# A change to a kernel

A Trainium2 kernel in Tile for eight cores. Each change is traced through the code before it is run; then its result is given, and at the end why.

## The inputs

From the reference program:

~~~python
kernel_name = 'mk_adj_ffn_d1_adj_r2_20ecc3'
~~~

The reference program's inputs, by name, type and shape, before any split over the cores:

~~~text
x: bfloat16 [128, 128, 128]
adj: bfloat16 [128, 128, 128]
L0_gnn_e_weight: bfloat16 [128, 128]
L0_gnn_Wx: bfloat16 [128, 128]
L0_gnn_Wh: bfloat16 [128, 128]
L0_gnn_b: bfloat16 [128]
L0_ffn_gate_w: bfloat16 [128, 16]
L0_ffn_gate_b: bfloat16 [16]
L0_ffn_w1: bfloat16 [16, 128, 256]
L0_ffn_b1: bfloat16 [16, 256]
L0_ffn_w2: bfloat16 [16, 256, 128]
L0_ffn_b2: bfloat16 [16, 128]
L0_ffn_gamma: bfloat16 [128]
L0_ffn_beta: bfloat16 [128]
~~~

## The kernel

This version passes the check below.

~~~python
import contextlib
from concourse import mybir, masks
import concourse.bass as bass
BF = mybir.dt.bfloat16
F32 = mybir.dt.float32
ALU = mybir.AluOpType
ACTF = mybir.ActivationFunctionType
ENG = mybir.EngineType
NB = 16
L = 128
D = 128
NE = 16
S = 8
NCH = L // S
SP_ = 32
NA = 10
NXP = 5
NSEM = 16
def input_shard_spec():
    cores = ("core_a", "core_b", "hbm")
    return {"x": (cores, None, None), "adj": (cores, None, None)}
def kernel(tc, ins, outs):
    nc = tc.nc
    x, adj = ins["x"], ins["adj"]
    out = outs[0]
    st = contextlib.ExitStack()
    with st:
        st.enter_context(tc.manual_schedule())
        cst = st.enter_context(tc.tile_pool(name="cst", bufs=1))
        wk = st.enter_context(tc.tile_pool(name="wk", bufs=3))
        big = st.enter_context(tc.tile_pool(name="big", bufs=3))
        hp = st.enter_context(tc.tile_pool(name="hp", bufs=5))
        dr = st.enter_context(tc.tile_pool(name="dr", bufs=3, space=bass.MemoryType.DRAM))
        ppx = st.enter_context(tc.tile_pool(name="ppx", bufs=2, space=bass.MemoryType.PSUM))
        ppz = st.enter_context(tc.tile_pool(name="ppz", bufs=3, space=bass.MemoryType.PSUM))
        ppo = st.enter_context(tc.tile_pool(name="ppo", bufs=1, space=bass.MemoryType.PSUM))
        ppt = st.enter_context(tc.tile_pool(name="ppt", bufs=2, space=bass.MemoryType.PSUM))
        x_l = cst.tile([128, NB, D], BF, name="x_l")
        g_l = cst.tile([128, NB, L], BF, name="g_l")
        ew = cst.tile([128, 128], BF, name="ew")
        wx = cst.tile([128, 128], BF, name="wx")
        wh = cst.tile([128, 128], BF, name="wh")
        bvec = cst.tile([128, 1], BF, name="bvec")
        gw = cst.tile([128, NE], BF, name="gw")
        b2 = cst.tile([128, D], BF, name="b2")
        gam = cst.tile([128, D], BF, name="gam")
        bet = cst.tile([128, D], BF, name="bet")
        gbt = cst.tile([128, NE], BF, name="gbt")
        w1 = cst.tile([128, NE, 256], BF, name="w1")
        w1a = cst.tile([128, NE, 256], BF, name="w1a")
        x_t = cst.tile([128, NCH, D], BF, name="x_t")
        w2 = cst.tile([128, NE, 2, D], BF, name="w2")
        def ld_x(c):
            def f():
                nc.sync.dma_start(out=x_t[:, c, :], in_=x[:, c * S:(c + 1) * S, :].rearrange("b t d -> b (t d)"))
            return f
        for q in range(4):
            bs = slice(q * 4, q * 4 + 4)
            nc.sync.dma_start(out=x_l[:, bs, :], in_=x[bs].rearrange("b l d -> l b d"))
            nc.sync.dma_start(out=g_l[:, bs, :], in_=adj[bs].rearrange("b l d -> l b d"))
        nc.scalar.dma_start(out=ew[:], in_=ins["L0_gnn_e_weight"][:, :])
        nc.scalar.dma_start(out=wx[:], in_=ins["L0_gnn_Wx"][:, :])
        warm = cst.tile([128, 1], F32, name="warm")
        nc.vector.memset(warm[:], 0.0)
        nc.scalar.activation(warm[:], warm[:], ACTF.Tanh)
        nc.sync.dma_start(out=bvec[:], in_=ins["L0_gnn_b"][:].rearrange("(p o) -> p o", o=1))
        nc.sync.dma_start(out=wh[:], in_=ins["L0_gnn_Wh"][:, :])
        nc.sync.dma_start(out=gw[:], in_=ins["L0_ffn_gate_w"][:, :])
        for c in range(4):
            ld_x(c)()
        nc.sync.dma_start(out=w1[:], in_=ins["L0_ffn_w1"].rearrange("e h f -> h e f"))
        nc.sync.dma_start(out=w1a[127:128, :, :], in_=ins["L0_ffn_b1"].rearrange("(o e) f -> o e f", o=1))
        nc.sync.dma_start(out=gbt[:], in_=ins["L0_ffn_gate_b"][:].partition_broadcast(128))
        nc.sync.dma_start(out=bet[:], in_=ins["L0_ffn_beta"][:].partition_broadcast(128))
        nc.sync.dma_start(out=w2[:], in_=ins["L0_ffn_w2"].rearrange("e (a p) h -> p e a h", p=128))
        nc.vector.memset(b2[:], 0.0)
        nc.sync.dma_start(out=b2[0:NE, :], in_=ins["L0_ffn_b2"][:, :])
        nc.sync.dma_start(out=gam[:], in_=ins["L0_ffn_gamma"][:].partition_broadcast(128))
        idf = cst.tile([128, 128], F32, name="idf")
        masks.make_identity(nc, idf[:])
        half = cst.tile([128, 4], F32, name="half")
        nc.gpsimd.memset(half[:], 0.5)
        nhalf = cst.tile([128, 1], F32, name="nhalf")
        nc.gpsimd.memset(nhalf[:], -0.5)
        h0 = cst.tile([128, NB], BF, name="h0")
        nc.vector.memset(h0[:], 0.0)
        ones = cst.tile([128, 512], BF, name="ones")
        nc.vector.memset(ones[:], 1.0)
        Gp = [cst.tile([128, 128], BF, name=f"Gp{i}") for i in range(2)]
        xa = [cst.tile([128, 128], BF, name=f"xa{i}") for i in range(2)]
        for i in range(2):
            nc.vector.memset(Gp[i][:], 0.0)
            nc.vector.memset(xa[i][:], 1.0)
        cmat = cst.tile([128, 128], BF, name="cmat")
        nc.vector.tensor_scalar(cmat[:], idf[:], 1.0 / 128, None, ALU.subtract)
        idb = cst.tile([128, 128], BF, name="idb")
        nc.vector.tensor_copy(idb[:], idf[:])
        amat = cst.tile([128, 128], BF, name="amat")
        nc.gpsimd.affine_select(out=amat[:], in_=idb[:], compare_op=ALU.is_ge, fill=-1.0, base=126,
                                pattern=[[0, 128]], channel_multiplier=-1)
        rmat = cst.tile([128, 128], BF, name="rmat")
        nc.vector.tensor_copy(rmat[:], idb[:])
        nc.vector.memset(rmat[:, 127:128], -1.0)
        nc.gpsimd.affine_select(out=rmat[:], in_=rmat[:], compare_op=ALU.is_ge, fill=0.0, base=126,
                                pattern=[[0, 128]], channel_multiplier=-1)
        bdiag = cst.tile([128, 128], BF, name="bdiag")
        igh = cst.tile([128, 128 + NE], BF, name="igh")
        nc.vector.tensor_copy(igh[:, 0:128], idf[:])
        gl = cst.tile([128, NE], BF, name="gl")
        W = cst.tile([128, 128], BF, name="W")
        xT = cst.tile([128, NCH, 128], BF, name="xT")
        P_sb = cst.tile([128, L, NB], BF, name="P_sb")
        def rsq(o, v):
            nc.gpsimd.tensor_scalar(o, v, 1e-5, None, ALU.add)
            nc.gpsimd.tensor_tensor(o, o, nhalf[:], ALU.pow)
        pst = {}
        def fuse_w():
            p_e = ppt.tile([128, 128], F32, name="pt", tag="pt")
            nc.tensor.matmul(p_e[:], lhsT=ew[:], rhs=cmat[:], start=True, stop=True)
            ewT = cst.tile([128, 128], BF, name="ewT")
            nc.scalar.copy(ewT[:], p_e[:])
            p_w = ppt.tile([128, 128], F32, name="pt", tag="pt")
            nc.tensor.matmul(p_w[:], lhsT=ewT[:], rhs=wx[:], start=True, stop=True)
            nc.scalar.copy(W[:], p_w[:])
        def prep_stats(q):
            mv = wk.tile([128, 4, 2], F32, name="mv", bufs=4)
            sums = wk.tile([128, 4], F32, name="sums", bufs=4)
            rs = wk.tile([128, 4], F32, name="rs", bufs=4)
            pst[q] = mv, sums, rs
            stt = wk.tile([128, 4, 6], F32, name="stt", bufs=4)
            for j in range(4):
                nc.vector.bn_stats(stt[:, j, :], x_l[:, q * 4 + j, :])
            for j in range(4):
                nc.vector.bn_aggr(mv[:, j, :], stt[:, j, :])
            nc.gpsimd.tensor_scalar(rs[:], mv[:, :, 1], 1e-5, None, ALU.add)
            nc.gpsimd.tensor_tensor(rs[:], rs[:], half[:], ALU.pow)
            for j in range(4):
                junk = wk.tile([128, L], BF, name="junk")
                nc.scalar.activation(junk[:], g_l[:, q * 4 + j, :], ACTF.Copy, accum_out=sums[:, j:j + 1])
        def prep_agg(q):
            bs = slice(q * 4, q * 4 + 4)
            mv, sums, rs = pst[q]
            ri = wk.tile([128, 4], F32, name="ri", bufs=4)
            nc.vector.scalar_tensor_tensor(ri[:], sums[:], 1e-7, rs[:], ALU.max, ALU.mult)
            rr = wk.tile([128, 4], F32, name="rr", bufs=4)
            nc.vector.reciprocal(rr[:], ri[:])
            pz = ppz.tile([128, 4, 128], F32, name="pz", tag="pz")
            xs = wk.tile([128, 4, D], BF, name="xs", bufs=4)
            nc.vector.tensor_tensor(xs[:], x_l[:, bs, :], rr[:].unsqueeze(2).to_broadcast([128, 4, D]), ALU.mult)
            for j in range(4):
                nc.tensor.matmul(pz[:, j, :], lhsT=xs[:, j, :], rhs=g_l[:, q * 4 + j, :], start=True, stop=True)
            if q < 3:
                nc.scalar.copy(P_sb[:, :, bs], pz[:].rearrange("p b m -> p m b"))
            else:
                nc.scalar.copy(P_sb[:, 0:SP_, bs], pz[:, :, 0:SP_].rearrange("p b m -> p m b"))
                nc.vector.tensor_copy(P_sb[:, SP_:, bs], pz[:, :, SP_:].rearrange("p b m -> p m b"))
        yT = {}
        psx = {}
        def scan_bias(k):
            def f():
                p = ppx.tile([128, SP_, NB], F32, name="px", tag="px")
                psx[k] = p
                nc.tensor.matmul(p[:], lhsT=bdiag[:], rhs=ones[:], start=True, stop=False, skip_group_check=True)
            return f
        def scan_pre(k, lo=0, hi=SP_):
            def f():
                nc.tensor.matmul(psx[k][:, lo:hi, :], lhsT=W[:], rhs=P_sb[:, k * SP_ + lo:k * SP_ + hi, :],
                                 start=False, stop=False, skip_group_check=True)
            return f
        prep_stats(0)
        prep_stats(1)
        fuse_w()
        prep_agg(0)
        prep_stats(2)
        prep_agg(1)
        prep_stats(3)
        nc.vector.tensor_scalar(bdiag[:], idf[:], bvec[:, 0:1], None, ALU.mult)
        scan_bias(0)()
        prep_agg(2)
        prep_agg(3)
        units = []
        def add(key, fn):
            units.append((key, len(units), fn))
        def aug_gate():
            p = ppt.tile([128, NE], F32, name="pt", tag="pt")
            nc.tensor.matmul(p[:], lhsT=cmat[:], rhs=gw[:], start=True, stop=True)
            nc.vector.tensor_copy(igh[:, 128:], p[:])
            nc.vector.tensor_tensor(gl[:], p[:], igh[:, 128:], ALU.subtract)
        def aug_w1(e):
            def f():
                p = ppz.tile([128, 256], F32, name="pz", tag="pz")
                nc.tensor.matmul(p[:], lhsT=amat[:], rhs=w1[:, e, :], start=True, stop=True)
                nc.vector.tensor_copy(w1a[0:127, e, :], p[0:127, :])
            return f
        def tr_x(c):
            def f():
                p = ppt.tile([128, 128], BF, name="pt", tag="pt")
                nc.tensor.transpose(p[:], x_t[:, c, :], idb[:])
                nc.vector.tensor_copy(xT[:, c, :], p[:])
            return f
        def scan_step(t):
            def f():
                c, tl = divmod(t, S)
                if tl == 0:
                    yT[c] = big.tile([128, NB, S], BF, name="yT", bufs=5)
                if t == 0:
                    hprev = h0[:]
                else:
                    pc, ptl = divmod(t - 1, S)
                    hprev = yT[pc][:, :, ptl]
                ps = psx[t // SP_][:, t % SP_, :]
                nc.tensor.matmul(ps, lhsT=wh[:], rhs=hprev, start=False, stop=True, skip_group_check=True)
            return f
        def scan_act(t):
            def f():
                c, tl = divmod(t, S)
                nc.scalar.activation(yT[c][:, :, tl], psx[t // SP_][:, t % SP_, :], ACTF.Tanh)
            return f
        ev = [dr.tile([8, 128, D], BF, name=f"ev{c}", bufs=1) for c in range(NCH)]
        osb = [cst.tile([128, D], BF, name=f"osb{c}") for c in range(NCH)]
        env = {c: {} for c in range(NCH)}
        po_all = ppo.tile([128, 2, D], F32, name="po")
        cc = st.enter_context(tc.collective(replica_groups=[list(range(8))],
                                            shared_outs=[e[:] for e in ev], sems=NSEM))
        def stage_a(c, ab):
            e_ = env[c]
            def a0():
                p = ppt.tile([128, 128 + NE], F32, name="pt", tag="pt")
                yf = yT[c][:].rearrange("p b t -> p (b t)")
                pg = p[:, 128:]
                nc.tensor.matmul(p[:], lhsT=yf, rhs=igh[:], start=True, stop=False, skip_group_check=True)
                nc.tensor.matmul(pg, lhsT=yf, rhs=gl[:], start=False, stop=False, skip_group_check=True)
                nc.tensor.matmul(pg, lhsT=xT[:, c, :], rhs=igh[:, 128:], start=False, stop=False, skip_group_check=True)
                nc.tensor.matmul(pg, lhsT=xT[:, c, :], rhs=gl[:], start=False, stop=True, skip_group_check=True)
                e_["p"] = p
            def a1():
                x1 = e_["x1"] = wk.tile([128, D], F32, name="x1", bufs=3)
                nc.vector.tensor_tensor(x1[:], e_["p"][:, 0:128], x_t[:, c, :], ALU.add)
            def a2():
                stt = e_["st"] = wk.tile([128, 6], F32, name="st1")
                nc.vector.bn_stats(stt[:], e_["x1"][:])
            def a3():
                mv = e_["mv"] = wk.tile([128, 2], F32, name="mv1")
                nc.vector.bn_aggr(mv[:], e_["st"][:])
            def a4():
                r = e_["r"] = wk.tile([128, 1], F32, name="r1")
                rsq(r[:], e_["mv"][:, 1:2])
            def a4b():
                e_["x1b"] = wk.tile([128, D], F32, name="x1b", bufs=6)
                nc.gpsimd.tensor_tensor(e_["x1b"][:], e_["x1"][:], bet[:], ALU.add)
            def a5():
                lg = e_["lg"] = wk.tile([128, NE], F32, name="lg")
                nc.vector.scalar_tensor_tensor(lg[:], e_["p"][:, 128:], e_["r"][:, 0:1], gbt[:], ALU.mult, ALU.add)
            def a6():
                mx = e_["mx"] = wk.tile([128, 8], F32, name="mx")
                nc.vector.max(mx[:], e_["lg"][:])
            def a7():
                nc.vector.tensor_scalar(xa[c % 2][:, 0:127], e_["x1"][:, 0:127], e_["mv"][:, 0:1], e_["r"][:, 0:1],
                                        ALU.subtract, ALU.mult)
            def a8():
                ctr = e_["ctr"] = wk.tile([128, 1], F32, name="ctr")
                mx = e_["mx"]
                nc.vector.tensor_scalar(ctr[:], mx[:, 0:1], mx[:, 1:2], -0.5, ALU.add, ALU.mult)
            def a9():
                msk = e_["msk"] = wk.tile([128, NE], F32, name="msk")
                nc.vector.tensor_scalar(msk[:], e_["lg"][:], e_["mx"][:, 1:2], 0.5, ALU.is_ge, ALU.mult)
            def a10():
                th = e_["th"] = wk.tile([128, NE], F32, name="th")
                nc.scalar.activation(th[:], e_["lg"][:], ACTF.Tanh, bias=e_["ctr"][:, 0:1])
            def a11():
                nc.vector.scalar_tensor_tensor(Gp[c % 2][:, 0:NE], e_["th"][:], 1.0, e_["msk"][:], ALU.add, ALU.mult)
            def a12():
                p2 = ppt.tile([128, 128], BF, name="pt", tag="pt")
                nc.tensor.transpose(p2[:], xa[c % 2][:], idb[:])
                e_["p2"] = p2
            def a13():
                e_["xaT"] = big.tile([128, 128], BF, name="xaT", bufs=5)
                nc.scalar.copy(e_["xaT"][:], e_["p2"][:])
            def a14():
                p = ppt.tile([128, 128], BF, name="pt", tag="pt")
                nc.tensor.transpose(p[:], Gp[c % 2][:], idb[:])
                e_["p3"] = p
            def a15():
                e_["GT"] = big.tile([128, 128], BF, name="GT", bufs=5)
                nc.scalar.copy(e_["GT"][:], e_["p3"][:])
            def a16():
                wbc = e_["wbc"] = big.tile([128, NE, 128], BF, name="wbc", bufs=3)
                scr = dr.tile([NE, 128], BF, name="scr")
                nc.sync.dma_start(out=scr[:], in_=e_["GT"][0:NE, :])
                nc.sync.dma_start(out=wbc[:].rearrange("p e t -> p (e t)"),
                                  in_=scr[:].rearrange("e t -> (e t)").partition_broadcast(128))
            loose = (0.05, 0.5, 0.9, 1.3, 1.5, 2.3, 3.4, 3.7, 3.75, 4.1, 4.15, 4.4, 4.9, 5.3, 5.5, 6.4, 6.8, 7.0)
            fast = ((0.05, a0), (0.4, a1), (0.65, a2), (0.95, a3), (1.15, a4), (1.9, a4b), (2.1, a5), (2.35, a6),
                         (2.4, a7), (2.7, a8), (2.75, a9), (2.95, a10), (2.9, a12), (3.2, a13), (3.4, a11),
                         (3.6, a14), (3.8, a15), (4.1, a16))
            for (d, f), dl in zip(fast, loose):
                add(ab + (d if c < 2 else dl), f)
        def XS(c, i):
            def f():
                if i == 0:
                    env[c]["xs"] = big.tile([128, NA, 128], BF, name="xse", bufs=3)
                n = NA - NXP
                en, a, b = ((nc.vector, 0, n), (nc.gpsimd, n, n + 2), (nc.gpsimd, n + 2, NA))[i]
                en.tensor_tensor(env[c]["xs"][:, a:b, :], env[c]["wbc"][:, a:b, :],
                                 env[c]["xaT"][:].unsqueeze(1).to_broadcast([128, b - a, 128]), ALU.mult)
            return f
        ga = []
        for i in range(0, NA, 2):
            ga.append(("A", [(i, 0), (i, 1), (i + 1, 0), (i + 1, 1)]))
        d0 = NA
        gd = [("D", [(d0 + k, 0) for k in range(4)]), ("D", [(d0 + k, 1) for k in range(4)]),
              ("D", [(d0 + 4, 0), (d0 + 5, 0), (d0 + 4, 1), (d0 + 5, 1)])]
        groups = [gd[0], ga[0], gd[1], ga[1], ga[2], gd[2], ga[3], ga[4]]
        def Z(c, g, k):
            def f():
                kind, blk = groups[g]
                e_ = env[c]
                if k == 0:
                    e_["pz", g] = ppz.tile([128, 4, 128], F32, name="pz", tag="pz")
                    e_["h", g] = hp.tile([128, 4, 128], BF, name="h")
                pz, h = e_["pz", g], e_["h", g]
                lo, hi = 2 * k, 2 * k + 2
                for j in range(lo, hi):
                    e, f_ = blk[j]
                    rhs = e_["xaT"][:] if kind == "D" else e_["xs"][:, e, :]
                    nc.tensor.matmul(pz[:, j, :], lhsT=w1a[:, e, f_ * 128:(f_ + 1) * 128], rhs=rhs,
                                     start=True, stop=True)
            return f
        def RELU(c, g, k):
            def f():
                kind, blk = groups[g]
                e_ = env[c]
                pz, h = e_["pz", g], e_["h", g]
                e0 = blk[0][0]
                if kind == "A":
                    nc.scalar.activation(h[:, 2 * k:2 * k + 2, :], pz[:, 2 * k:2 * k + 2, :], ACTF.Relu)
                elif blk[0][1] != blk[3][1]:
                    nc.vector.scalar_tensor_tensor(h[:, 2 * k:2 * k + 2, :], pz[:, 2 * k:2 * k + 2, :], 0.0,
                                                   e_["wbc"][:, e0:e0 + 2, :], ALU.max, ALU.mult)
                elif k == 0:
                    nc.vector.scalar_tensor_tensor(h[:], pz[:], 0.0, e_["wbc"][:, e0:e0 + 4, :], ALU.max, ALU.mult)
            return f
        def M2(c, g, k):
            def f():
                kind, blk = groups[g]
                e_ = env[c]
                po = po_all[:, c % 2, :]
                if g == 0 and k == 0:
                    nc.tensor.matmul(po, lhsT=e_["GT"][:], rhs=b2[:], start=True, stop=False, skip_group_check=True)
                    nc.tensor.matmul(po, lhsT=e_["xaT"][:], rhs=rmat[:], start=False, stop=False,
                                     skip_group_check=True)
                h = e_["h", g]
                for j in (2 * k, 2 * k + 1):
                    e, f_ = blk[j]
                    nc.tensor.matmul(po, lhsT=h[:, j, :], rhs=w2[:, e, f_, :],
                                     start=False, stop=(g == 7 and j == 3), skip_group_check=True)
            return f
        def stage_o(c, lb):
            e_ = env[c]
            def l0():
                y2 = e_["y2"] = wk.tile([128, D], F32, name="y2")
                nc.scalar.copy(y2[:], po_all[:, c % 2, :])
            def l1():
                stt = e_["st2"] = wk.tile([128, 6], F32, name="st2")
                nc.vector.bn_stats(stt[:], e_["y2"][:])
            def l2():
                mv = e_["mv2"] = wk.tile([128, 2], F32, name="mv2")
                nc.vector.bn_aggr(mv[:], e_["st2"][:])
            def l3():
                r = e_["r2"] = wk.tile([128, 1], F32, name="r2")
                rsq(r[:], e_["mv2"][:, 1:2])
            def l4():
                o1 = e_["o1"] = wk.tile([128, D], F32, name="o1")
                nc.vector.scalar_tensor_tensor(o1[:], e_["y2"][:], e_["mv2"][:, 0:1], gam[:],
                                               ALU.subtract, ALU.mult)
            def l5():
                nc.vector.scalar_tensor_tensor(osb[c][:], e_["o1"][:], e_["r2"][:, 0:1], e_["x1b"][:],
                                               ALU.mult, ALU.add)
            for d, f in ((0, l0), (0.3, l1), (0.7, l2), (0.9, l3), (1.3, l4), (2.6, l5), (3.0, SEND(c)),
                         (8.0, STORE(c))):
                add(lb + d, f)
        pend = {}
        def SEND(c):
            def f():
                k = c * NSEM // NCH
                pend[k] = pend.get(k, 0) + cc.remote_dma_broadcast_einops(
                    ev[c][:], osb[c][:], remote_sem=cc.sems[k], repeat="R p f -> S R p f")
                if c == NCH - 1 or (c + 1) * NSEM // NCH != k:
                    cc.wait_inc(cc.sems[k], pend[k], acquire=[ev[d][:] for d in range(NCH) if d * NSEM // NCH == k])
            return f
        def STORE(c):
            def f():
                nc.sync.dma_start(out=out[:, c * S:(c + 1) * S, :].rearrange("n t d -> n (t d)"),
                                  in_=ev[c][:].rearrange("r (b t) d -> (r b) (t d)", t=S))
            return f
        TF = 5.1
        T0 = 0.455
        f0 = S * T0 + 9.8
        n0 = int(f0 / T0)
        t1 = (f0 + (NCH - 1) * TF - 21 - n0 * T0) / (L - n0)
        def ts(n):
            return n * T0 if n <= n0 else n0 * T0 + (n - n0) * t1
        add(-0.5, scan_pre(0, 0, 8))
        add(-0.1, scan_pre(0, 8, SP_))
        add(-0.05, aug_gate)
        for c in range(4):
            add(0.1 + c * 0.3, tr_x(c))
        for c in range(4, NCH):
            add(ts(c * S) - 8, ld_x(c))
            add(ts(c * S), tr_x(c))
        for i in range(16):
            add((1.5 + i * 0.45), aug_w1((i + 10) % 16))
        for k in range(1, L // SP_):
            add(ts(k * SP_) - 6, scan_bias(k))
            add(ts(k * SP_) - 5, scan_pre(k))
        for t in range(L):
            add(ts(t), scan_step(t))
            add(ts(t) + 0.2, scan_act(t))
        for c in range(NCH):
            fb = f0 + c * TF
            ab = max(ts((c + 1) * S) + (0 if c < 2 else 0.3), fb - 16)
            stage_a(c, ab)
            for i in range(3):
                add(max(ab + (9.2 if c < 2 else 12.0), fb - 3) + 0.9 * max(0, i - 1), XS(c, i))
            G8 = TF / 8
            for g in range(8):
                for k in range(2):
                    add(fb + G8 * (g + 1.02 + 0.42 * k), RELU(c, g, k))
                    add(fb + G8 * (g + k / 2), Z(c, g, k))
                    add(fb + G8 * (3.1 + g * 0.9 + k * 0.45), M2(c, g, k))
            stage_o(c, fb + G8 * 9.9)
        units.sort(key=lambda u: (u[0], u[1]))
        for _, _, fn in units:
            fn()
~~~

## The check

Each version is built for the chip and then run in the instruction-level simulator with its race detector on. The run must end, and the outputs must be finite and agree with the reference within bounds. A version can fail by a data race, a semaphore race, a deadlock, NaN or inf, wrong values, a read of memory that it has not written, or a refusal by the build. The simulator fills memory that was never written with NaN and refuses most reads of bytes that still belong to an earlier tile. Tile gives a tile its slot at its first write; tiles of one tag take their slots in the order in which the code first writes them, while other ready work may be reordered; a deadlock over slots is found when the kernel is built.

## Change 1, to the kernel above

~~~diff
--- before.py
+++ after.py
@@ -33,8 +33,8 @@
         dr = st.enter_context(tc.tile_pool(name="dr", bufs=3, space=bass.MemoryType.DRAM))
         ppx = st.enter_context(tc.tile_pool(name="ppx", bufs=2, space=bass.MemoryType.PSUM))
         ppz = st.enter_context(tc.tile_pool(name="ppz", bufs=3, space=bass.MemoryType.PSUM))
-        ppo = st.enter_context(tc.tile_pool(name="ppo", bufs=1, space=bass.MemoryType.PSUM))
-        ppt = st.enter_context(tc.tile_pool(name="ppt", bufs=2, space=bass.MemoryType.PSUM))
+        ppo = st.enter_context(tc.tile_pool(name="ppo", bufs=2, space=bass.MemoryType.PSUM))
+        ppt = st.enter_context(tc.tile_pool(name="ppt", bufs=1, space=bass.MemoryType.PSUM))
         x_l = cst.tile([128, NB, D], BF, name="x_l")
         g_l = cst.tile([128, NB, L], BF, name="g_l")
         ew = cst.tile([128, 128], BF, name="ew")
@@ -66,12 +66,14 @@
         nc.sync.dma_start(out=bvec[:], in_=ins["L0_gnn_b"][:].rearrange("(p o) -> p o", o=1))
         nc.sync.dma_start(out=wh[:], in_=ins["L0_gnn_Wh"][:, :])
         nc.sync.dma_start(out=gw[:], in_=ins["L0_ffn_gate_w"][:, :])
-        for c in range(4):
+        for c in range(8):
             ld_x(c)()
         nc.sync.dma_start(out=w1[:], in_=ins["L0_ffn_w1"].rearrange("e h f -> h e f"))
         nc.sync.dma_start(out=w1a[127:128, :, :], in_=ins["L0_ffn_b1"].rearrange("(o e) f -> o e f", o=1))
         nc.sync.dma_start(out=gbt[:], in_=ins["L0_ffn_gate_b"][:].partition_broadcast(128))
         nc.sync.dma_start(out=bet[:], in_=ins["L0_ffn_beta"][:].partition_broadcast(128))
+        for c in range(8, NCH):
+            ld_x(c)()
         nc.sync.dma_start(out=w2[:], in_=ins["L0_ffn_w2"].rearrange("e (a p) h -> p e a h", p=128))
         nc.vector.memset(b2[:], 0.0)
         nc.sync.dma_start(out=b2[0:NE, :], in_=ins["L0_ffn_b2"][:, :])
@@ -192,11 +194,12 @@
                 nc.tensor.matmul(p[:], lhsT=amat[:], rhs=w1[:, e, :], start=True, stop=True)
                 nc.vector.tensor_copy(w1a[0:127, e, :], p[0:127, :])
             return f
-        def tr_x(c):
-            def f():
-                p = ppt.tile([128, 128], BF, name="pt", tag="pt")
-                nc.tensor.transpose(p[:], x_t[:, c, :], idb[:])
-                nc.vector.tensor_copy(xT[:, c, :], p[:])
+        def tr_x(i):
+            def f():
+                p = ppz.tile([128, 4, 128], BF, name="pz", tag="pz")
+                for j in range(4):
+                    nc.tensor.transpose(p[:, j, :], x_t[:, 4 * i + j, :], idb[:])
+                nc.vector.tensor_copy(xT[:, 4 * i:4 * i + 4, :], p[:])
             return f
         def scan_step(t):
             def f():
@@ -216,10 +219,11 @@
                 c, tl = divmod(t, S)
                 nc.scalar.activation(yT[c][:, :, tl], psx[t // SP_][:, t % SP_, :], ACTF.Tanh)
             return f
+        TF = 5.0
+        G8 = TF / 8
         ev = [dr.tile([8, 128, D], BF, name=f"ev{c}", bufs=1) for c in range(NCH)]
         osb = [cst.tile([128, D], BF, name=f"osb{c}") for c in range(NCH)]
         env = {c: {} for c in range(NCH)}
-        po_all = ppo.tile([128, 2, D], F32, name="po")
         cc = st.enter_context(tc.collective(replica_groups=[list(range(8))],
                                             shared_outs=[e[:] for e in ev], sems=NSEM))
         def stage_a(c, ab):
@@ -236,6 +240,9 @@
             def a1():
                 x1 = e_["x1"] = wk.tile([128, D], F32, name="x1", bufs=3)
                 nc.vector.tensor_tensor(x1[:], e_["p"][:, 0:128], x_t[:, c, :], ALU.add)
+            def a1b():
+                pg = e_["pg"] = wk.tile([128, NE], F32, name="pg")
+                nc.scalar.copy(pg[:], e_["p"][:, 128:])
             def a2():
                 stt = e_["st"] = wk.tile([128, 6], F32, name="st1")
                 nc.vector.bn_stats(stt[:], e_["x1"][:])
@@ -250,7 +257,7 @@
                 nc.gpsimd.tensor_tensor(e_["x1b"][:], e_["x1"][:], bet[:], ALU.add)
             def a5():
                 lg = e_["lg"] = wk.tile([128, NE], F32, name="lg")
-                nc.vector.scalar_tensor_tensor(lg[:], e_["p"][:, 128:], e_["r"][:, 0:1], gbt[:], ALU.mult, ALU.add)
+                nc.vector.scalar_tensor_tensor(lg[:], e_["pg"][:], e_["r"][:, 0:1], gbt[:], ALU.mult, ALU.add)
             def a6():
                 mx = e_["mx"] = wk.tile([128, 8], F32, name="mx")
                 nc.vector.max(mx[:], e_["lg"][:])
@@ -282,25 +289,26 @@
                 e_["p3"] = p
             def a15():
                 e_["GT"] = big.tile([128, 128], BF, name="GT", bufs=5)
-                nc.scalar.copy(e_["GT"][:], e_["p3"][:])
+                nc.vector.tensor_copy(e_["GT"][:], e_["p3"][:])
             def a16():
                 wbc = e_["wbc"] = big.tile([128, NE, 128], BF, name="wbc", bufs=3)
                 scr = dr.tile([NE, 128], BF, name="scr")
                 nc.sync.dma_start(out=scr[:], in_=e_["GT"][0:NE, :])
                 nc.sync.dma_start(out=wbc[:].rearrange("p e t -> p (e t)"),
                                   in_=scr[:].rearrange("e t -> (e t)").partition_broadcast(128))
-            loose = (0.05, 0.5, 0.9, 1.3, 1.5, 2.3, 3.4, 3.7, 3.75, 4.1, 4.15, 4.4, 4.9, 5.3, 5.5, 6.4, 6.8, 7.0)
-            fast = ((0.05, a0), (0.4, a1), (0.65, a2), (0.95, a3), (1.15, a4), (1.9, a4b), (2.1, a5), (2.35, a6),
-                         (2.4, a7), (2.7, a8), (2.75, a9), (2.95, a10), (2.9, a12), (3.2, a13), (3.4, a11),
-                         (3.6, a14), (3.8, a15), (4.1, a16))
-            for (d, f), dl in zip(fast, loose):
-                add(ab + (d if c < 2 else dl), f)
+            fast = ((0.05, a0), (0.4, a1), (0.38, a1b), (0.65, a2), (0.95, a3), (1.15, a4), (1.9, a4b), (2.1, a5),
+                    (2.35, a6), (2.4, a7), (2.7, a8), (2.75, a9), (2.95, a10), (2.9, a12), (3.2, a13), (3.4, a11),
+                    (3.6, a14), (3.8, a15), (4.1, a16))
+            slots = ((3.3, a0), (4.0, a1), (3.7, a1b), (4.65, a2), (5.0, a3), (5.2, a4), (7.8, a4b), (7.15, a5),
+                     (7.5, a6), (7.65, a7), (8.1, a8), (8.3, a9), (9.04, a10), (8.4, a12), (9.4, a13), (10.0, a11),
+                     (10.4, a14), (10.9, a15), (11.3, a16))
+            for (d, f), (ds, _) in zip(fast, slots):
+                add(ab + d if c < 3 else slot(8 * (c - 3) + ds), f)
         def XS(c, i):
             def f():
                 if i == 0:
                     env[c]["xs"] = big.tile([128, NA, 128], BF, name="xse", bufs=3)
-                n = NA - NXP
-                en, a, b = ((nc.vector, 0, n), (nc.gpsimd, n, n + 2), (nc.gpsimd, n + 2, NA))[i]
+                en, a, b = ((nc.gpsimd, 0, 2), (nc.gpsimd, 2, NXP), (nc.vector, NXP, NA))[i]
                 en.tensor_tensor(env[c]["xs"][:, a:b, :], env[c]["wbc"][:, a:b, :],
                                  env[c]["xaT"][:].unsqueeze(1).to_broadcast([128, b - a, 128]), ALU.mult)
             return f
@@ -344,7 +352,9 @@
             def f():
                 kind, blk = groups[g]
                 e_ = env[c]
-                po = po_all[:, c % 2, :]
+                if g == 0 and k == 0:
+                    e_["po"] = ppo.tile([128, D], F32, name="po")
+                po = e_["po"][:]
                 if g == 0 and k == 0:
                     nc.tensor.matmul(po, lhsT=e_["GT"][:], rhs=b2[:], start=True, stop=False, skip_group_check=True)
                     nc.tensor.matmul(po, lhsT=e_["xaT"][:], rhs=rmat[:], start=False, stop=False,
@@ -359,7 +369,7 @@
             e_ = env[c]
             def l0():
                 y2 = e_["y2"] = wk.tile([128, D], F32, name="y2")
-                nc.scalar.copy(y2[:], po_all[:, c % 2, :])
+                nc.scalar.copy(y2[:], e_["po"][:])
             def l1():
                 stt = e_["st2"] = wk.tile([128, 6], F32, name="st2")
                 nc.vector.bn_stats(stt[:], e_["y2"][:])
@@ -376,9 +386,9 @@
             def l5():
                 nc.vector.scalar_tensor_tensor(osb[c][:], e_["o1"][:], e_["r2"][:, 0:1], e_["x1b"][:],
                                                ALU.mult, ALU.add)
-            for d, f in ((0, l0), (0.3, l1), (0.7, l2), (0.9, l3), (1.3, l4), (2.6, l5), (3.0, SEND(c)),
-                         (8.0, STORE(c))):
-                add(lb + d, f)
+            for d, f in ((11.3, l0), (12.35, l1), (13.05, l2), (13.35, l4), (14.6, l3), (16.6, l5), (17.3, SEND(c)),
+                         (26, STORE(c))):
+                add(lb + G8 * d, f)
         pend = {}
         def SEND(c):
             def f():
@@ -393,21 +403,18 @@
                 nc.sync.dma_start(out=out[:, c * S:(c + 1) * S, :].rearrange("n t d -> n (t d)"),
                                   in_=ev[c][:].rearrange("r (b t) d -> (r b) (t d)", t=S))
             return f
-        TF = 5.1
         T0 = 0.455
         f0 = S * T0 + 9.8
         n0 = int(f0 / T0)
-        t1 = (f0 + (NCH - 1) * TF - 21 - n0 * T0) / (L - n0)
+        def slot(x):
+            return f0 + G8 * x
         def ts(n):
-            return n * T0 if n <= n0 else n0 * T0 + (n - n0) * t1
+            return n * T0 if n <= n0 else slot(n - n0 + 0.47)
         add(-0.5, scan_pre(0, 0, 8))
         add(-0.1, scan_pre(0, 8, SP_))
         add(-0.05, aug_gate)
-        for c in range(4):
-            add(0.1 + c * 0.3, tr_x(c))
-        for c in range(4, NCH):
-            add(ts(c * S) - 8, ld_x(c))
-            add(ts(c * S), tr_x(c))
+        for i in range(4):
+            add(0.1 + i * 2.5, tr_x(i))
         for i in range(16):
             add((1.5 + i * 0.45), aug_w1((i + 10) % 16))
         for k in range(1, L // SP_):
@@ -415,20 +422,20 @@
             add(ts(k * SP_) - 5, scan_pre(k))
         for t in range(L):
             add(ts(t), scan_step(t))
-            add(ts(t) + 0.2, scan_act(t))
+            add(ts(t) + (0.2 if t <= n0 else 0.41 * G8), scan_act(t))
         for c in range(NCH):
             fb = f0 + c * TF
-            ab = max(ts((c + 1) * S) + (0 if c < 2 else 0.3), fb - 16)
+            ab = ts((c + 1) * S)
             stage_a(c, ab)
-            for i in range(3):
-                add(max(ab + (9.2 if c < 2 else 12.0), fb - 3) + 0.9 * max(0, i - 1), XS(c, i))
-            G8 = TF / 8
+            for i in range(2):
+                add(max(ab + 9.0, fb - 5 * G8) + 0.9 * i, XS(c, i))
+            add(fb + 2.2 * G8, XS(c, 2))
             for g in range(8):
                 for k in range(2):
                     add(fb + G8 * (g + 1.02 + 0.42 * k), RELU(c, g, k))
                     add(fb + G8 * (g + k / 2), Z(c, g, k))
-                    add(fb + G8 * (3.1 + g * 0.9 + k * 0.45), M2(c, g, k))
-            stage_o(c, fb + G8 * 9.9)
+                    add(fb + G8 * (g + 3.25 + k / 2), M2(c, g, k))
+            stage_o(c, fb)
         units.sort(key=lambda u: (u[0], u[1]))
         for _, _, fn in units:
             fn()
~~~

### Trace

1. The hunks in order.
 - Pools: `ppo` goes from 1 buffer to 2, `ppt` from 2 to 1.
 - Loads: all sixteen `ld_x` now stand at the front.
 - `tr_x(i)` makes four transposes into one `pz` tile instead of one into `pt`.
 - `TF` becomes 5.0, `G8` becomes 0.625, and `po_all` goes.
 - `a1b` copies the gate columns to a new SBUF tile `pg`, which `a5` now reads.
 - `a15` moves from ScalarE to VectorE.
 - The `loose` table becomes `slots`, used from c=3.
 - `XS` is re-split over engines.
 - `M2` and `l0` use a per-chunk `po`.
 - The `stage_o` times change, `l4` comes before `l3`, and `ts` uses `slot` after `n0`.
 - The calls of `tr_x`, `scan_act`, `XS`, `M2` and `stage_o` follow.

2. PSUM space. Banks are 2 (`ppx`) + 3 (`ppz`) + 2 (`ppo`) + 1 (`ppt`) = 8. The Trainium skill's PSUM page gives 8 banks per partition, so the pools fit exactly. `tr_x` writes [128,4,128] bf16, 1 KiB, inside a 2 KiB `pz` slot.

3. Do the hoisted loads feed `tr_x`? Every `x_t[:, c, :]` is written by its `ld_x` before any unit runs, and `tr_x(0..3)` at 0.1, 2.6, 5.1 and 7.6 write `xT` chunks 0-3, 4-7, 8-11 and 12-15. Chunk 0 reads `xT` at 3.69 and chunk 4 much later. Each output is bf16 like its input, with unit step and even runs, so the transpose writes are legal. All readers have a writer.

4. `pg` and `a5`. `a1b` writes `pg` at ab+0.38 on ScalarE from PSUM into SBUF, and `a5` reads it at ab+2.1. From c=3 the slots are 3.7 and 7.15. The three buffers of `pg` cover one chunk every 8 slots. `a1` on VectorE and `a1b` on ScalarE read one bank; Tile serialises two engines on one bank, so no conflict follows.

5. Per-chunk `po`. It is first written at slot 8c+3.25 by the `start=True` matmul. The last `M2` (g=7, k=1) is at 8c+10.75, `l0` reads at 8c+11.3, and chunk c+2 writes at 8c+19.25. Two buffers suffice. Each `po` has its own bank, so one chunk's `start=True` cannot clear the bits of another.

6. Scan times. f0 = 3.64+9.8 = 13.44 and n0 = int(29.54) = 29. ts(29) = 13.195 with act at 13.395; ts(30) = slot(1.47) = 14.36 with act at slot 1.88; step 31 is at slot 2.47 and act at 2.88. `a0` of chunk 3 is at slot 3.3, after act 31. Chunk 15 needs t=127, act at slot 98.88, and its `a0` is at 99.3. `scan_bias(2)` reuses the bank of `psx[0]` at ts(64)-6 = slot(35.47)-6 = slot 25.87, past act 31. The order holds.

7. `XS`. Expert columns are 0-2, 2-5 and 5-10, which together cover NA=10. For c=0, i=0 is at max(12.64, 10.315) = 12.64 and i=1 at 13.54; group 1 (experts 0,1) runs `Z` at 14.065, group 3 (experts 2,3) at 15.315, and group 4 (experts 4,5) at 15.94. i=2 is at 13.44+1.375 = 14.815, before 15.94. `wbc` for chunk 0 is written at 7.74. GpSimd touches only SBUF here. No read precedes its writer.

8. Other ring depths. `GT` is written at 8c-13.1 and last read at 8c+3.25; five buffers return at 8c+26.9. `x1b` is written at 8c-16.2 and read by `l5` at 8c+16.6; six buffers return at 8c+31.8. `h` of group g is first written at g+1.02 and last read at g+3.75; five buffers return at g+6.02. `pz` is released at g+1.44 and three buffers return at g+3. `l3` at 14.6 uses `mv2` from 13.05 and precedes `l5` at 16.6. All are wide enough.

9. The single `pt` slot from c=3. `a0` 3.3 to `a1` 4.0, `a12` 8.4 to `a13` 9.4, `a14` 10.4 to `a15` 10.9, and the next `a0` at 11.3. No two lives overlap. Chunk 2 ends `a15` at 10.92+3.8 = 14.72 and chunk 3 starts at 15.50, also clear.

10. The single `pt` slot for the first chunks. Is the `fast` spacing as clean? Chunk 0 has ab = 3.64: `a14` at 7.24 and `a15` at 7.44. Chunk 1 has ab = 7.28: `a0` at 7.33. So chunk 1's `nc.tensor.matmul(p[:], lhsT=yf, ...)` first writes a new `pt` tile while `e_["p3"]` of chunk 0 still awaits `nc.vector.tensor_copy(e_["GT"][:], e_["p3"][:])`. With two buffers the new tile had its own bank; with one, `a0` must wait for `a15`.

11. Is that only a delay, or a cycle? `a15` needs `a14`, issued on TensorE before `a0`, so that pair alone is no cycle. The units between 7.33 and 7.44 decide. `aug_w1` with i=13 lies at 1.5+13*0.45 = 7.35. Its matmul into `pz` follows `a0` on TensorE, and its `nc.vector.tensor_copy(w1a[0:127, e, :], p[0:127, :])` precedes `a15` on VectorE.

12. With each engine in code order, the chain is as follows. TensorE stands at `a0`, waiting for `a15`'s release. VectorE stands at the `aug_w1` copy, waiting for the `aug_w1` matmul. That matmul is behind `a0`. This is a closed ring. The Trainium skill's PSUM page has VectorE's queue strict FIFO and TensorE's matmuls starting and completing in program order, so the chip opens nothing; only reordering at build could.

13. Does the code permit that reordering? `st.enter_context(tc.manual_schedule())` points to code order being kept, but its body is not printed. If ready work may pass a blocked `a0`, the `aug_w1` matmul goes first and the ring opens. The move of `a15` to VectorE matters here: on ScalarE the release would not sit behind the `aug_w1` copy.

14. Chunk 1 to 2: `a14` 10.88, `a0` 10.97, `a15` 11.08. `aug_w1` ended at 8.25, and no VectorE unit that needs TensorE lies between, so this overlap is only a wait under per-engine order.

15. Weighing. Values, space, operands and initialisation close. The one open fault is the 7.33 / 7.35 / 7.44 ring over the single `ppt` slot, which the build would report as a slot deadlock if it keeps manual order. That is the forecast, with doubt kept for a scheduler that lets the `aug_w1` matmul pass.

Verdict before the run: it deadlocks (chance of passing: 36 in 100).

### Result

The version deadlocked.

~~~text
concourse.bass_interp.DeadlockException: Deadlock detected!
Tile pt_534 (needed by I-535, InstMatmult from kernel.py::235) is waiting for a slot of tag 'pt' (without tag= or offset=, a tile's tag is its name) of pool 'ppt' (bufs=1); all of that tag's slots are held by pt_530.
If the tiles on a line above must be live at the same time, raise bufs= for their tag or give some of them another tag.
Core 0, ins I-536, InstMatmult from kernel.py::236 deadlocked waiting for instruction I-535, InstMatmult from kernel.py::235 to start in instruction I-536
Core 0, ins I-537, InstMatmult from kernel.py::237 deadlocked waiting for instruction I-535, InstMatmult from kernel.py::235 to start in instruction I-537
Core 0, ins I-537, InstMatmult from kernel.py::237 deadlocked waiting for instruction I-536, InstMatmult from kernel.py::236 to start in instruction I-537
Core 0, ins I-538, InstMatmult from kernel.py::238 deadlocked waiting for instruction I-535, InstMatmult from kernel.py::235 to start in instruction I-538
Core 0, ins I-538, InstMatmult from kernel.py::238 deadlocked waiting for instruction I-537, InstMatmult from kernel.py::237 to start in instruction I-538
Core 0, ins I-540, InstMatmult from kernel.py::194 deadlocked waiting for instruction I-538, InstMatmult from kernel.py::238 to start in instruction I-540
Core 0, ins I-541, InstTensorCopy from kernel.py::195 deadlocked waiting for instruction I-540, InstMatmult from kernel.py::194 to complete in instruction I-541
Core 0, ins I-543, InstTensorCopy from kernel.py::292 deadlocked waiting for instruction I-541, InstTensorCopy from kernel.py::195 to start in instruction I-543
Core 0, ins I-546, InstMatmult from kernel.py::201 deadlocked waiting for instruction I-540, InstMatmult from kernel.py::194 to start in instruction I-546
Core 0, ins I-547, InstMatmult from kernel.py::201 deadlocked waiting for instruction I-546, InstMatmult from concourse/kernel
~~~

## Trying a fix

Steps 10 to 12 found it. `pt_530` is chunk 0's `p3`, `pt_534` chunk 1's `a0` tile; I-535, I-540, I-541 and I-543 are `a0`, the `aug_w1` matmul, its copy and `a15`. Repair: `a15` must precede the next `a0` in code order, for chunk 1 too.

~~~diff
--- before.py
+++ after.py
@@ -299,5 +299,5 @@
             fast = ((0.05, a0), (0.4, a1), (0.38, a1b), (0.65, a2), (0.95, a3), (1.15, a4), (1.9, a4b), (2.1, a5),
                     (2.35, a6), (2.4, a7), (2.7, a8), (2.75, a9), (2.95, a10), (2.9, a12), (3.2, a13), (3.4, a11),
-                    (3.6, a14), (3.8, a15), (4.1, a16))
+                    (3.6, a14), (3.65, a15), (4.1, a16))
             slots = ((3.3, a0), (4.0, a1), (3.7, a1b), (4.65, a2), (5.0, a3), (5.2, a4), (7.8, a4b), (7.15, a5),
                      (7.5, a6), (7.65, a7), (8.1, a8), (8.3, a9), (9.04, a10), (8.4, a12), (9.4, a13), (10.0, a11),
~~~

Chunk 0's `a15` comes at 7.29, before `a0` at 7.33; chunk 1's comes at 10.93, before 10.97; chunk 2's at 14.57 precedes 15.50. `a14` at 3.6 still precedes `a15` at 3.65, and `a16` follows. Every later `pt` life then ends before the next begins, and the PSUM total stays 8 banks. The `pz`, `h`, `po`, `wbc` and `xse` rings also recount clean. A second fault hidden by the early stop is the remaining risk. Chance of passing: 90 in 100.

The patched version passed the check.

The pass confirms that ordering `a15` before the next `a0` opens the ring; the hunks were tested only together, and not on a chip. It cures the fault for the check. Only one entry of `fast` moves, and no hunk is given up. The repair's "must" meets a ring only for chunk 0, whose ring the messages print; for chunk 1, where step 14 finds only a wait, the earlier `a15` is a precaution. With one slot, `a0` had to wait for `a15` anyway, so the patch adds no needless order. Moving the early chunks' `a0` later would be another place to mend.

## Why change 1 failed

The rule is that a new tile of a full tag waits for the last access, read or write, of the tile whose slot it takes; where each engine keeps code order, that access (here the read in `a15`) must not stand behind work that needs something the waiting engine does after the new tile's first write. It comes from the slot message and each engine's order. Before the change the times 7.33 and 7.44 were the same, but `bufs=2` gave `a0` its own slot, and `a15` on ScalarE was not behind the `aug_w1` copy.

On a chip. The build stops while the instructions are being ordered, so no program exists and nothing reaches a chip.

The trace in hindsight. The forecast was right, and steps 10 to 12 decided it. Step 13 left open whether ready work may pass a blocked `a0`, because the body of `manual_schedule` is not printed; the result settles that here it did not. Step 14's wait between chunks 1 and 2 (10.97 before 11.08) was never reached by the failing run. The patched version removes it too, with `a15` at 10.93, so its harmlessness is not run.

To carry over. When a hand-ordered kernel cuts the slots of a tag, check each new tile's first write against the last access, read or write, of the tile whose slot it takes. If the first write comes earlier in code order, look between the two for work that the last access waits for, on its own engine or through others, and that needs something the writer's engine does after that first write.
